# A change to a kernel

A Trainium2 kernel in Tile for eight cores. Each change is traced through the code before it is run; then its result is given, and at the end why.

## The inputs

From the reference program:

~~~python
kernel_name = 'mk_prb_d2_jaxref_r8_1374e3'
~~~

The reference program's inputs, by name, type and shape, before any split over the cores:

~~~text
L0_attn_x: bfloat16 [32, 256, 128]
L0_attn_W_qkv: bfloat16 [128, 384]
L0_attn_W_out: bfloat16 [128, 128]
L0_ffn_router_w: bfloat16 [64, 128]
L0_ffn_e_bias: bfloat16 [64]
L0_ffn_Wg: bfloat16 [64, 128, 64]
L0_ffn_Wu: bfloat16 [64, 128, 64]
L0_ffn_Wd: bfloat16 [64, 64, 128]
L0_ffn_SWg: bfloat16 [128, 128]
L0_ffn_SWu: bfloat16 [128, 128]
L0_ffn_SWd: bfloat16 [128, 128]
L1_attn_Wq: bfloat16 [128, 128]
L1_attn_bq: bfloat16 [128]
L1_attn_Wk: bfloat16 [128, 128]
L1_attn_bk: bfloat16 [128]
L1_attn_Wv: bfloat16 [128, 128]
L1_attn_bv: bfloat16 [128]
L1_attn_Wm1: bfloat16 [256, 128]
L1_attn_bm1: bfloat16 [128]
L1_attn_Wm2: bfloat16 [128, 128]
L1_attn_bm2: bfloat16 [128]
L1_attn_Wo: bfloat16 [256, 128]
L1_attn_bo: bfloat16 [128]
L1_ffn_gate_w: bfloat16 [8, 128]
L1_ffn_w1: bfloat16 [8, 256, 128]
L1_ffn_w2: bfloat16 [8, 128, 256]
L1_ffn_w3: bfloat16 [8, 256, 128]
~~~

## The kernel

This version passes the check below.

~~~python
import contextlib
import numpy as np
import ml_dtypes
import concourse.bass as bass
import concourse.tile as tile
from concourse import mybir
BF = mybir.dt.bfloat16
HF = mybir.dt.float16
I32 = mybir.dt.int32
U16 = mybir.dt.uint16
F32 = mybir.dt.float32
ACT = mybir.ActivationFunctionType
ALU = mybir.AluOpType
AX = mybir.AxisListType
def input_shard_spec():
    eight = (("core_a", "core_b", "hbm"), None, None)
    return {"L0_attn_x": eight, "L0_ffn_Wg": eight, "L0_ffn_Wu": eight, "L0_ffn_Wd": eight,
            "L1_ffn_w1": eight, "L1_ffn_w2": eight, "L1_ffn_w3": eight}
def _constants():
    P = np.arange(128)
    ident = np.eye(128, dtype=np.float32)
    blk = (P[:, None] // 8 == P[None, :] // 8).astype(np.float32)
    M2 = np.arange(256)
    caus = np.concatenate([np.where(M2[None, :] > 2 * P[:, None] + a, -1e30, 0.0) for a in range(2)], 1).astype(np.float32)
    inv = (1.0 / 500000.0 ** (np.arange(0, 8, 2, dtype=np.float32) / 8)).astype(np.float32)
    t = np.arange(256, dtype=np.float32)
    fr = t[:, None] * inv[None, :]
    emb = np.concatenate([fr, fr], -1)
    cos, sin = np.cos(emb), np.sin(emb)
    sc = 8.0 ** -0.5
    order = np.concatenate([2 * P, 2 * P + 1])
    cosq = np.tile(cos[order].T, (16, 1)) * sc
    sinq = np.tile(sin[order].T, (16, 1)) * sc
    ctk = cos.reshape(128, 16)
    stk = sin.reshape(128, 16)
    blkc = (P[:, None] // 8 == np.arange(16)[None, :]).astype(np.float32)
    cat = np.concatenate([ident, blk, blkc, cosq, sinq, ctk, stk], 1).astype(np.float16)
    E = np.arange(64)
    same = (E[:, None] % 2 == E[None, :] % 2).astype(np.float32)
    lower = same * (E[None, :] < E[:, None])
    rows = E[None, :].repeat(64, 0)
    cols = np.stack([32.0 * E, 64.0 * (E // 2), E % 2], 1)
    sort = np.concatenate([same, lower, cols, rows], 1).astype(np.float16)
    return np.concatenate([ident, caus], 1).astype(ml_dtypes.bfloat16), cat, sort
def kernel(tc, ins, outs):
    nc = tc.nc
    V, S, G, T, SY = nc.vector, nc.scalar, nc.gpsimd, nc.tensor, nc.sync
    out = outs[0]
    cb_np, ch_np, cs_np = _constants()
    constb = nc.inline_tensor(cb_np, name="kconstb")
    consth = nc.inline_tensor(ch_np, name="kconsth")
    consts_ = nc.inline_tensor(cs_np, name="kconsts")
    NCONST = ch_np.shape[1]
    coef_dr = nc.dram_tensor("coef_dr", [2, 64, 512], HF)
    gate_dr = nc.dram_tensor("gate_dr", [8, 1024], HF)
    ET = mybir.EngineType
    MAIN = 20
    CH = 4
    with (
        tc.tile_pool(name="w", bufs=1) as wp,
        tc.tile_pool(name="a", bufs=1) as ap_,
        tc.tile_pool(name="r", bufs=2) as rp,
        tc.tile_pool(name="r4", bufs=7) as r4,
        tc.tile_pool(name="cbp", bufs=7) as cbp,
        tc.tile_pool(name="pmp", bufs=1) as pmp,
        tc.tile_pool(name="bp", bufs=3) as bp,
        tc.tile_pool(name="ps", bufs=6, space=bass.MemoryType.PSUM) as pp,
        tc.tile_pool(name="pa", bufs=1, space=bass.MemoryType.PSUM) as pa,
    ):
        cnt = [0]
        def ps(shape=(128, 512), dt=F32):
            cnt[0] += 1
            return pp.tile(list(shape), dt, tag="ps", name=f"ps{cnt[0]}")
        def st(pool, shape, dt=HF, name=None, tag=None):
            cnt[0] += 1
            kw = {"tag": tag} if tag else {}
            return pool.tile(list(shape), dt, name=name or f"t{cnt[0]}", **kw)
        S.preload_act_table_set("natural_log_exp_and_others")
        x_sb = st(wp, [128, 8, 128], BF, name="x_sb")
        xr = ins["L0_attn_x"][:, :, :].rearrange("b (p h) d -> p b (h d)", p=128)
        cbf = st(wp, [128, 640], BF, name="cbf")
        rw_sb = st(wp, [64, 128], BF, name="rw_sb")
        eb_sb = st(wp, [128, 64], BF, name="eb_sb")
        ebc = st(wp, [64, 1], BF, name="ebc")
        csr = st(wp, [64, cs_np.shape[1]], name="csr")
        wqkv = st(wp, [128, 384], BF, name="wqkv")
        cst = st(wp, [128, NCONST], name="cst")
        SY.dma_start(out=x_sb[:, 0:4, :].rearrange("p (b h) d -> p b (h d)", b=2), in_=xr[:, 0:2, :])
        S.dma_start(out=ebc[:], in_=ins["L0_ffn_e_bias"][:].unsqueeze(1))
        SY.dma_start(out=rw_sb[:], in_=ins["L0_ffn_router_w"][:, :])
        S.dma_start(out=cbf[:, 0:128], in_=constb[:, 0:128])
        SY.dma_start(out=eb_sb[:], in_=ins["L0_ffn_e_bias"][:].unsqueeze(0).to_broadcast([128, 64]))
        S.dma_start(out=csr[:], in_=consts_[:, :])
        SY.dma_start(out=x_sb[:, 4:8, :].rearrange("p (b h) d -> p b (h d)", b=2), in_=xr[:, 2:4, :])
        swg, swu, swd = (st(wp, [128, 128], BF, name=n) for n in ("swg", "swu", "swd"))
        wout = st(wp, [128, 128], BF, name="wout")
        wg, wu = (st(bp, [128, 64, 64], BF, tag="big", name=n) for n in ("wg", "wu"))
        wd = st(bp, [128, 32, 128], BF, tag="big", name="wd")
        wsh = [st(wp, [128, 512], BF, name=f"wsh{k}") for k in range(3)]
        bcol = st(wp, [128, 4], BF, name="bcol")
        bo_sb = st(wp, [1, 128], BF, name="bo_sb")
        gw_sb = st(wp, [8, 128], BF, name="gw_sb")
        sq = {}
        for n in ("Wq", "Wk", "Wv", "Wm2"):
            sq[n] = st(wp, [128, 128], BF, name=n)
        for n in ("Wm1", "Wo"):
            sq[n] = st(wp, [128, 2, 128], BF, name=n)
        def mid_loads():
            SY.dma_start(out=swg[:], in_=ins["L0_ffn_SWg"][:, :])
            SY.dma_start(out=swu[:], in_=ins["L0_ffn_SWu"][:, :])
            SY.dma_start(out=swd[:], in_=ins["L0_ffn_SWd"][:, :])
            SY.dma_start(out=wout[:], in_=ins["L0_attn_W_out"][:, :])
        def late_loads():
            SY.dma_start(out=cbf[:, 128:640], in_=constb[:, 128:640])
            SY.dma_start(out=gw_sb[:], in_=ins["L1_ffn_gate_w"][:, :])
            for n in ("Wq", "Wk", "Wv", "Wm2"):
                SY.dma_start(out=sq[n][:], in_=ins["L1_attn_" + n][:, :])
            for n in ("Wm1", "Wo"):
                SY.dma_start(out=sq[n][:], in_=ins["L1_attn_" + n][:, :].rearrange("(a p) d -> p a d", p=128))
            for j, n in enumerate(("bq", "bv", "bm1", "bm2")):
                SY.dma_start(out=bcol[:, j:j + 1], in_=ins["L1_attn_" + n][:].unsqueeze(1))
            SY.dma_start(out=bo_sb[:], in_=ins["L1_attn_bo"][:].unsqueeze(0))
        l1rs = st(wp, [128, 1536], BF, name="l1rs", tag="l1rs")
        l1raw = l1rs[:, 0:768].rearrange("p (k f) -> p k f", k=3)
        l1sh = l1rs[:, 768:1536]
        l1w = st(wp, [128, 8, 768], BF, name="l1w")
        def l1_loads():
            for k, n in enumerate(("w1", "w3")):
                SY.dma_start(out=l1raw[:, k, :], in_=ins["L1_ffn_" + n][0, :, :].rearrange("(p a) d -> p (a d)", a=2))
            SY.dma_start(out=l1raw[:, 2, :], in_=ins["L1_ffn_w2"][0, :, :])
        def l1_transpose():
            p = ps((128, 6, 128), BF)
            for q in range(6):
                k, aa = q // 2, q % 2
                T.transpose(p[:, q, :], l1raw[:, k, 128 * aa:128 * aa + 128] if k < 2 else l1raw[:, 2, aa::2], ident)
            S.copy(l1sh, p[:].rearrange("p q f -> p (q f)"))
        def l1_gather():
            with tc.collective(replica_groups=[list(range(8))], shared_outs=[l1w[:]], sems=1) as cc:
                (recv,) = cc.sems
                cc.remote_dma_broadcast_einops(l1w[:], l1sh, remote_sem=recv, repeat="R p f -> S p R f")
                cc.wait_inc(recv, 16, acquire=[l1w[:]])
        def l1_w(e, k, aa):
            return l1w[:, e, 256 * k + 128 * aa:256 * k + 128 * aa + 128]
        ident = cbf[:, 0:128]
        caus = cbf[:, 128:640]
        idh = cst[:, 0:128]
        blkc = cst[:, 128:272]
        cosq = cst[:, 272:528]
        sinq = cst[:, 528:784]
        ctk = cst[:, 784:800].rearrange("p (a j) -> p a j", a=2)
        stk = cst[:, 800:816].rearrange("p (a j) -> p a j", a=2)
        same, lower = csr[:, 0:64], csr[:, 64:128]
        ecol, dcol, parc = csr[:, 128:129], csr[:, 129:130], csr[:, 130:131]
        iota64 = csr[:, 131:195]
        def load_shards():
            for k, n in enumerate(("Wg", "Wu")):
                SY.dma_start(out=wsh[k][:].rearrange("p (e i) -> p e i", e=8), in_=ins["L0_ffn_" + n][:, :, :].rearrange("e h i -> h e i"))
            SY.dma_start(out=wsh[2][:].rearrange("p (s h) -> p s h", s=4), in_=ins["L0_ffn_Wd"][:, :, :].rearrange("(s b) i h -> (b i) s h", b=2))
            SY.dma_start(out=cst[:], in_=consth[:, :])
            SY.dma_start(out=wqkv[:], in_=ins["L0_attn_W_qkv"][:, :])
        def gather_weights(k):
            full = (wg, wu, wd)[k][:].rearrange("p a b -> p (a b)").rearrange("p (r f) -> p r f", r=8)
            with tc.collective(replica_groups=[list(range(8))], shared_outs=[full], sems=1) as cc:
                (recv,) = cc.sems
                cc.remote_dma_broadcast_einops(full, wsh[k][:], remote_sem=recv, repeat="R p f -> S p R f")
                cc.wait_inc(recv, 16, acquire=[full])
        load_shards()
        for k in range(3):
            gather_weights(k)
        accs = [pa.tile([128, 4, 128], F32, name=f"acc{z}") for z in range(2)]
        zrow = st(wp, [1, 640], BF, name="zrow")
        G.memset(zrow[:], 0.0)
        ones1 = st(wp, [1, 128], name="ones1")
        G.memset(ones1[:], 1.0)
        onec = st(wp, [128, 1], name="onec")
        G.memset(onec[:], 1.0)
        epsc = st(wp, [128, 4], F32, name="epsc")
        G.memset(epsc[:, 2:3], -1e-6)
        G.memset(epsc[:, 3:4], 1e-6)
        G.memset(epsc[:, 0:1], 1e-5)
        G.memset(epsc[:, 1:2], -1.0)
        def accmm(i, lhsT, rhs):
            return T.matmul(accs[i // 4][:, i % 4, :], lhsT, rhs, start=False, stop=True, skip_group_check=True)
        for hb in range(2):
            T.matmul(accs[hb][:], zrow[:, 512:640], zrow[:, 0:512], start=True, stop=True, skip_group_check=True)
        rst = st(ap_, [64, 6], F32, name="rst")
        rmv = st(ap_, [64, 2], F32, name="rmv")
        V.bn_stats(rst[:], rw_sb[:])
        V.bn_aggr(rmv[:], rst[:])
        rwh, rwl = st(ap_, [64, 128], BF, name="rwh"), st(ap_, [64, 128], BF, name="rwl")
        V.tensor_scalar(rwh[:], rw_sb[:], rmv[:, 0:1], None, ALU.subtract)
        V.scalar_tensor_tensor(rwl[:], rw_sb[:], rmv[:, 0:1], rwh[:], ALU.subtract, ALU.subtract)
        p = ps((128, 2, 64), BF)
        T.transpose(p[:, 0, :], rwh[:], ident[0:64, 0:64])
        T.transpose(p[:, 1, :], rwl[:], ident[0:64, 0:64])
        rwT = st(ap_, [128, 2, 64], BF, name="rwT")
        S.copy(rwT[:], p[:])
        stt = st(ap_, [128, 8, 6], F32, name="bst")
        mv = st(ap_, [128, 8, 2], F32, name="mv")
        rstd = st(ap_, [128, 8], F32, name="rstd")
        lnv = st(ap_, [128, 8], F32, name="lnv")
        nmr = st(ap_, [128, 8], F32, name="nmr")
        nrs = st(ap_, [128, 8], F32, name="nrs")
        xn = st(ap_, [128, 8, 128], name="xn")
        xT = st(ap_, [128, 8, 128], BF, name="xT")
        xnT = st(ap_, [128, 1024], name="xnT")
        for hb in range(2):
            i4 = slice(4 * hb, 4 * hb + 4)
            p = ps((128, 4, 128), BF)
            for i in range(4 * hb, 4 * hb + 4):
                T.transpose(p[:, i - 4 * hb, :], x_sb[:, i, :], ident)
            S.copy(xT[:, i4, :], p[:])
        plog = ps((128, 8, 64))
        def ln0a(hb):
            i4 = slice(4 * hb, 4 * hb + 4)
            R4 = range(4 * hb, 4 * hb + 4)
            for i in R4:
                V.bn_stats(stt[:, i, :], x_sb[:, i, :])
            for i in R4:
                V.bn_aggr(mv[:, i, :], stt[:, i:i + 1, :])
            S.activation(lnv[:, i4], mv[:, i4, 1], ACT.Ln, bias=epsc[:, 0:1])
            S.activation(rstd[:, i4], lnv[:, i4], ACT.Exp, scale=-0.5)
            V.tensor_scalar(nrs[:, i4], rstd[:, i4], -1.0, None, ALU.mult)
            for i in R4:
                for j in range(2):
                    T.matmul(plog[:, i, :], xT[:, i, :], rwT[:, j, :], start=(j == 0), stop=(j == 1))
        def ln0b(hb, act):
            i4 = slice(4 * hb, 4 * hb + 4)
            R4 = range(4 * hb, 4 * hb + 4)
            V.tensor_tensor(nmr[:, i4], nrs[:, i4], mv[:, i4, 0], ALU.mult)
            for i in R4:
                if i % 4 < act:
                    S.activation(xn[:, i, :], x_sb[:, i, :], ACT.Identity, bias=nmr[:, i:i + 1], scale=rstd[:, i:i + 1])
                else:
                    V.tensor_scalar(xn[:, i, :], x_sb[:, i, :], mv[:, i, 0:1], rstd[:, i:i + 1], ALU.subtract, ALU.mult)
            p = ps((128, 4, 128), HF)
            for i in R4:
                T.transpose(p[:, i - 4 * hb, :], xn[:, i, :], idh)
            S.copy(xnT[:, 512 * hb:512 * hb + 512], p[:].rearrange("p a b -> p (a b)"))
        perm = idx = rrow = None
        def rank_experts():
            nonlocal perm, idx, rrow
            ebf = st(wp, [64, 1], F32, name="ebf")
            V.tensor_copy(ebf[:], ebc[:])
            parf = st(wp, [64, 1], F32, name="parf")
            V.tensor_copy(parf[:], parc)
            rk = st(wp, [64, 2], F32, name="rk")
            tmpr = st(wp, [64, 2, 64], name="tmpr")
            V.scalar_tensor_tensor(tmpr[:, 0, :], eb_sb[0:64, :], ebf[:], same, ALU.is_gt, ALU.mult, accum_out=rk[:, 0:1])
            V.scalar_tensor_tensor(tmpr[:, 1, :], eb_sb[0:64, :], ebf[:], lower, ALU.is_equal, ALU.mult, accum_out=rk[:, 1:2])
            rank = st(wp, [64, 1], F32, name="rank")
            V.tensor_tensor(rank[:], rk[:, 0:1], rk[:, 1:2], ALU.add)
            slotv = st(wp, [64, 1], F32, name="slotv")
            V.scalar_tensor_tensor(slotv[:], rank[:], 2.0, parf[:], ALU.mult, ALU.add)
            rank1 = st(wp, [64, 1], name="rank1")
            V.tensor_scalar(rank1[:], rank[:], 1.0, None, ALU.add)
            perm = st(wp, [64, 64], name="perm")
            V.tensor_scalar(perm[:], iota64, slotv[:], None, ALU.is_equal)
            yield
            pg_ = st(wp, [64, 4, 8, 16], name="pg_")
            S.copy(pg_[:], perm[:].rearrange("p (c j) -> p c j", c=4).unsqueeze(2).to_broadcast([64, 4, 8, 16]))
            pd_ = st(wp, [64, 2, 2, 4, 16], name="pd_")
            for b in range(2):
                S.copy(pd_[:, :, b, :, :], perm[:].rearrange("p (k s b) -> p k s b", k=2, b=2)[:, :, :, b].unsqueeze(2).to_broadcast([64, 2, 4, 16]))
            pidx = ps((128, 6))
            for c in range(4):
                T.matmul(pidx[:, c:c + 1], pg_[:, c, :, :].rearrange("p g j -> p (g j)"), ecol, start=True, stop=True)
            for c in range(2):
                T.matmul(pidx[:, 4 + c:5 + c], pd_[:, c, :, :, :].rearrange("p b g j -> p (b g j)"), dcol, start=True, stop=True)
            prow = ps((1, 64))
            T.matmul(prow[:], rank1[:], idh[0:64, 0:64], start=True, stop=True)
            yield
            idx = st(wp, [128, 4, 2], U16, name="idx")
            V.tensor_copy(idx[:, 0:2, :].rearrange("p a b -> p (a b)"), pidx[:, 0:4])
            V.tensor_copy(idx[:, 2:4, 0], pidx[:, 4:6])
            V.tensor_scalar(idx[:, 2:4, 1], pidx[:, 4:6], 32.0, None, ALU.add)
            rrow = st(wp, [1, 64], F32, name="rrow")
            V.tensor_copy(rrow[:], prow[:])
            yield
        ws = [[None] * 2 for _ in range(3)]
        def sort_weights(k, q):
            raw = (wg, wu, wd)[k]
            t = st(wp, [128, 32, 64], BF, name=f"ws{k}{q}")
            ws[k][q] = t
            r_ = raw[:].bitcast(F32)
            if k == 2:
                r_ = r_.rearrange("p s (q d) -> p (s q) d", q=2)
            G.indirect_copy(t[:].bitcast(F32), r_, idx[:, (2 if k == 2 else 0) + q, :], True)
        def pair_w(s):
            q, j = s // 16, s % 16
            return (ws[0][q][:, 2 * j:2 * j + 2, :].rearrange("p a b -> p (a b)"),
                    ws[1][q][:, 2 * j:2 * j + 2, :].rearrange("p a b -> p (a b)"),
                    ws[2][q][:].rearrange("p (q s) d -> p s q d", q=2)[:, j, :, :])
        coefs, coefTs, kreg = [], [None, None], [None, None]
        def router(hb):
            i4 = slice(4 * hb, 4 * hb + 4)
            sc = st(rp, [128, 4, 64], F32, tag="sc")
            for j in range(4):
                S.activation(sc[:, j, :], plog[:, 4 * hb + j, :], ACT.Exp, scale=nrs[:, 4 * hb + j:4 * hb + j + 1])
            S.activation(sc[:], sc[:], ACT.Ln, bias=1.0)
            S.activation(sc[:], sc[:], ACT.Exp, scale=-1.0)
            yield
            sfc = st(rp, [128, 4, 64], F32, tag="sfc")
            V.tensor_tensor(sfc[:], sc[:], eb_sb[:].unsqueeze(1).to_broadcast([128, 4, 64]), ALU.add)
            yield
            sv = sfc[:].rearrange("p t (g k) -> p (t g) k", k=8)
            h4, l4 = st(rp, [128, 32, 4], F32, tag="h4"), st(rp, [128, 32, 4], F32, tag="l4")
            V.tensor_tensor(h4[:], sv[:, :, 0:4], sv[:, :, 4:8], ALU.max)
            yield
            V.tensor_tensor(l4[:], sv[:, :, 0:4], sv[:, :, 4:8], ALU.min)
            yield
            h2, l2 = st(rp, [128, 32, 2], F32, tag="rh2"), st(rp, [128, 32, 2], F32, tag="rl2")
            V.tensor_tensor(h2[:], h4[:, :, 0:2], h4[:, :, 2:4], ALU.min)
            yield
            V.tensor_tensor(l2[:], l4[:, :, 0:2], l4[:, :, 2:4], ALU.max)
            yield
            V.tensor_tensor(l2[:], l2[:], h2[:], ALU.max)
            yield
            V.tensor_tensor(h2[:], h4[:, :, 0:2], h4[:, :, 2:4], ALU.max)
            yield
            g1, g2 = st(rp, [128, 32], F32, tag="g1"), st(rp, [128, 32], F32, tag="g2")
            V.tensor_tensor(g1[:], h2[:, :, 0], h2[:, :, 1], ALU.min)
            yield
            V.tensor_tensor(g2[:], l2[:, :, 0], l2[:, :, 1], ALU.max)
            yield
            V.tensor_tensor(g2[:], g2[:], g1[:], ALU.max)
            yield
            V.tensor_tensor(g1[:], h2[:, :, 0], h2[:, :, 1], ALU.max)
            yield
            gs = st(rp, [128, 4, 8], F32, tag="gs")
            V.tensor_tensor(gs[:].rearrange("p t g -> p (t g)"), g1[:], g2[:], ALU.add)
            yield
            gm8 = st(rp, [128, 4, 8], F32, tag="gm8")
            for j in range(4):
                V.max(gm8[:, j, :], gs[:, j, :])
            yield
            gmask = st(rp, [128, 32], F32, tag="gmask")
            V.tensor_tensor(gmask[:].rearrange("p (t g) -> p t g", g=8), gs[:], gm8[:, :, 3:4].to_broadcast([128, 4, 8]), ALU.is_ge)
            yield
            V.tensor_tensor(sv, sv, gmask[:].unsqueeze(2).to_broadcast([128, 32, 8]), ALU.mult)
            yield
            em8 = st(rp, [128, 4, 8], F32, tag="em8")
            rep = st(rp, [128, 4, 64], F32, tag="rep")
            ssum = st(rp, [128, 4], F32, tag="ssum")
            for j in range(4):
                V.max(em8[:, j, :], sfc[:, j, :])
            yield
            for j in range(4):
                V.match_replace(rep[:, j, :], em8[:, j, :], sfc[:, j, :], -1e30)
            yield
            for j in range(4):
                V.scalar_tensor_tensor(sc[:, j, :], rep[:, j, :], -1e29, sc[:, j, :], ALU.is_le, ALU.mult, accum_out=ssum[:, j:j + 1])
            yield
            V.tensor_scalar(ssum[:], ssum[:], 1e-20, 0.4, ALU.add, ALU.mult)
            yield
            V.reciprocal(ssum[:], ssum[:])
            yield
            coef = st(rp, [128, 4, 64], tag="coef")
            V.tensor_tensor(coef[:], sc[:], ssum[:].unsqueeze(2).to_broadcast([128, 4, 64]), ALU.mult)
            yield
            p = ps((64, 4, 128), HF)
            for j in range(4):
                T.transpose(p[:, j, :], coef[:, j, :], idh)
            pk = ps((1, 64))
            for j in range(4):
                T.matmul(pk[:], onec[:], coef[:, j, :], start=(j == 0), stop=(j == 3))
            ct = st(ap_, [64, 512], name=f"coefT{hb}")
            S.copy(ct[:], p[:].rearrange("p a b -> p (a b)"))
            coefTs[hb] = ct
            kv_ = st(rp, [1, 64], F32, tag="kv_")
            V.scalar_tensor_tensor(kv_[:], pk[:], 0.0, rrow[:], ALU.is_gt, ALU.mult)
            km = st(rp, [1, 1], F32, tag="km")
            V.tensor_reduce(km[:], kv_[:], AX.X, ALU.max)
            ki = st(ap_, [1, 1], I32, name=f"ki{hb}")
            V.tensor_copy(ki[:], km[:])
            kreg[hb] = ki
            yield
        cbt = {}
        def cb_view(hb, s):
            return cbt[(hb, s // CH)][:, s % CH, :]
        def cb_load(eng, hb, c0, n, dst):
            for b in range(2):
                src = coef_dr[hb, :, :].rearrange("(s b) t -> b s t", b=2)[b, c0:c0 + n, :].unsqueeze(0).to_broadcast([64, n, 512])
                eng.dma_start(out=dst[64 * b:64 * b + 64, 0:n, :], in_=src)
        def coef_dma(hb):
            p = ps((64, 512))
            T.matmul(p[:], perm[:], coefTs[hb][:], start=True, stop=True)
            cs_ = st(ap_, [64, 512], name=f"coefS{hb}")
            S.copy(cs_[:], p[:])
            SY.dma_start(out=coef_dr[hb, :, :], in_=cs_[:])
        def cb_main(hb, lo, hi):
            for c in range(lo, hi):
                t = cbt[(hb, c)] = st(cbp, [128, CH, 512], tag="cb", name=f"cb{hb}{c}")
                cb_load(SY, hb, CH * c, CH, t)
        wrot = st(ap_, [128, 256], BF, name="wrot")
        a = wrot[:].rearrange("p (h j) -> p h j", j=8)
        bsrc = wqkv[:, 0:256].rearrange("p (h j) -> p h j", j=8)
        G.tensor_scalar(a[:, :, 0:4], bsrc[:, :, 4:8], -1.0, None, ALU.mult)
        G.tensor_copy(a[:, :, 4:8], bsrc[:, :, 0:4])
        kf = st(ap_, [128, 2, 8, 128], name="kf")
        vo = st(ap_, [128, 8, 144], name="vo")
        G.memset(vo[:, :, 128:144], 1.0)
        qf = st(ap_, [128, 2, 1024], name="qf")
        lastexp = [None]
        def feat(fe, fr, u1, u2, tags):
            x0 = st(rp, [128, 512], tag=tags[0])
            V.tensor_tensor(x0[:], u1[:], u2[:], ALU.add)
            xm = st(rp, [128, 512], tag=tags[1])
            V.tensor_scalar(xm[:], x0[:], 0.0, None, ALU.min)
            lastexp[0] = S.activation(fe, xm[:], ACT.Exp)
            S.activation(fr, x0[:], ACT.Relu)
        def attn0(hb):
            i4 = slice(4 * hb, 4 * hb + 4)
            pk, pkr, pv = ps((128, 4, 128)), ps((128, 4, 128)), ps((128, 4, 128))
            for j in range(4):
                i = 4 * hb + j
                lt = xnT[:, 128 * i:128 * i + 128]
                T.matmul(pk[:, j, :], lt, wqkv[:, 128:256], start=True, stop=True)
                T.matmul(pkr[:, j, :], lt, wrot[:, 128:256], start=True, stop=True)
                T.matmul(pv[:, j, :], lt, wqkv[:, 256:384], start=True, stop=True)
            S.copy(vo[:, i4, 0:128], pv[:])
            pq, pqr = ps(), ps()
            T.matmul(pq[:], wqkv[:, 0:128], xnT[:, 512 * hb:512 * hb + 512], start=True, stop=True)
            T.matmul(pqr[:], wrot[:, 0:128], xnT[:, 512 * hb:512 * hb + 512], start=True, stop=True)
            yield
            t1, t2 = st(rp, [128, 512], tag="rt1"), st(rp, [128, 512], tag="rt2")
            for tt, pz, tb in ((t1, pk, ctk), (t2, pkr, stk)):
                for b2 in range(2):
                    V.tensor_tensor(
                        tt[:, 256 * b2:256 * b2 + 256].rearrange("p (a h j) -> p a h j", a=2, j=8),
                        pz[:, 2 * b2:2 * b2 + 2, :].rearrange("p a (h j) -> p a h j", j=8),
                        tb.unsqueeze(2).to_broadcast([128, 2, 16, 8]), ALU.mult)
            yield
            feat(*(kf[:, z, i4, :].rearrange("p a b -> p (a b)") for z in range(2)), t1, t2, ("rx0", "rex"))
            t1, t2 = st(rp, [128, 512], tag="rt1"), st(rp, [128, 512], tag="rt2")
            for tt, pz, tb in ((t1, pq, cosq), (t2, pqr, sinq)):
                V.tensor_tensor(tt[:].rearrange("p (b t) -> p b t", b=2), pz[:].rearrange("p (b t) -> p b t", b=2),
                                tb.unsqueeze(1).to_broadcast([128, 2, 256]), ALU.mult)
            yield
            feat(*(qf[:, z, 512 * hb:512 * hb + 512] for z in range(2)), t1, t2, ("sg", "onT"))
            yield
        def attn0_tail(hb):
            pkv = ps((128, 2, 144))
            for b2 in range(2):
                for j in range(4):
                    i = 4 * hb + 2 * b2 + j // 2
                    T.matmul(pkv[:, b2, :], kf[:, j % 2, i, :], vo[:, i, :], start=(j == 0), stop=(j == 3))
            kvm = st(rp, [128, 2, 144], tag="kvm")
            V.tensor_tensor(kvm[:], pkv[:], blkc.unsqueeze(1).to_broadcast([128, 2, 144]), ALU.mult)
            yield
            yield
            pn, pd = ps((128, 4, 128)), ps((128, 4, 16))
            for dst, cols in ((pd, slice(128, 144)), (pn, slice(0, 128))):
                for j in range(4):
                    for z in range(2):
                        qs = qf[:, z, 512 * hb + 128 * j:512 * hb + 128 * j + 128]
                        T.matmul(dst[:, j, :], qs, kvm[:, j // 2, cols], start=(z == 0), stop=(z == 1))
            dm = st(rp, [128, 4, 16], F32, tag="dm")
            V.tensor_scalar(dm[:], pd[:], 1e-6, None, ALU.max)
            V.reciprocal(dm[:], dm[:])
            yield
            on = st(rp, [128, 4, 128], tag="on")
            V.tensor_tensor(on[:].rearrange("p a (h j) -> p a h j", j=8), pn[:].rearrange("p a (h j) -> p a h j", j=8),
                            dm[:].unsqueeze(3).to_broadcast([128, 4, 16, 8]), ALU.mult)
            yield
            yield
            p = ps((128, 4, 128), HF)
            for j in range(4):
                T.transpose(p[:, j, :], on[:, j, :], idh)
            onT = st(rp, [128, 4, 128], tag="onT")
            S.copy(onT[:], p[:])
            yield
            yield
            for j in range(4):
                accmm(4 * hb + j, onT[:, j, :], wout[:])
            yield
        mulc = [0]
        lastmm, lastb, lastcm = [None], [None], [None]
        def behind(last, f):
            if last[0] is None:
                f()
            else:
                with tc.issue_after(last[0]):
                    f()
        def mul_eng(frac):
            mulc[0] += frac
            if mulc[0] >= 1:
                mulc[0] -= 1
                return G
            return V
        class Unit:
            def __init__(self, w, rhs, base, cbv=None, frac=0.0, nat=False, pre=None, ev=False):
                self.w, self.rhs, self.base, self.cbv, self.frac, self.nat, self.pre, self.ev = w, rhs, base, cbv, frac, nat, pre, ev
            def a1(self):
                if self.pre:
                    self.pre()
                lg, lu, self.wd = self.w()
                rg, ru = self.rhs()
                pg, pu = ps(), ps()
                T.matmul(pg[:], lg, rg, start=True, stop=True)
                lastmm[0] = T.matmul(pu[:], lu, ru, start=True, stop=True).ins
                sg = st(rp, [128, 512], tag="sg")
                S.activation(sg[:], pg[:], ACT.Silu)
                if self.ev:
                    u16 = st(rp, [128, 512], tag="u16")
                    S.copy(u16[:], pu[:])
                    pu = u16
                self.pu, self.sg = pu, sg
            def a2(self):
                self.h = st(r4, [128, 512], tag="h")
                V.tensor_tensor(self.h[:], self.pu[:], self.sg[:], ALU.mult)
            def a3(self):
                if self.cbv is not None:
                    h2_ = st(r4, [128, 512], tag="h2")
                    eng = mul_eng(self.frac)
                    m = eng.tensor_tensor(h2_[:], self.h[:], self.cbv(), ALU.mult)
                    if eng is V:
                        lastcm[0] = m.ins
                    self.h = h2_
            def b(self):
                lastb[0] = unit_b(self.h, self.wd, self.base, self.nat)
        def unit_b(h, wdn, base, nat=False):
            for j in range(4):
                c0 = 256 * (j // 2) + j % 2
                m = accmm(base + j, h[:, c0:256 * (j // 2) + 256:2] if nat else h[:, 128 * j:128 * j + 128], wdn)
            return m.ins
        def xh(hb):
            return xnT[:, 512 * hb:512 * hb + 512]
        def shared0(hb):
            return Unit(lambda: (swg[:], swu[:], swd[:]), lambda: (xh(hb), xh(hb)), 4 * hb)
        def routed0(hb, s, cbv, frac, ev=False):
            return Unit(lambda: pair_w(s), lambda: (xh(hb), xh(hb)), 4 * hb, cbv, frac, ev=ev)
        def step(fillers):
            while fillers:
                try:
                    hp = fillers[0].__name__ in ("ln1", "gate")
                    with tc.high_priority() if hp else contextlib.nullcontext():
                        with tc.issue_after(lastmm[0]) if lastmm[0] is not None else contextlib.nullcontext():
                            next(fillers[0])
                    return
                except StopIteration:
                    fillers.pop(0)
        def drain(fillers):
            while fillers:
                step(fillers)
        carry = []
        def pipe(unit, pend, lag=5):
            pend.append(unit)
            if pend[-1]:
                behind(lastb, pend[-1].a1)
            if len(pend) > 1 and pend[-2]:
                behind(lastcm, pend[-2].a2)
            if len(pend) > 2 and pend[-3]:
                pend[-3].a3()
            if len(pend) > lag:
                u = pend.pop(0)
                if u:
                    u.b()
        def run_units(units, fillers=(), rest=True, flush=True, pend=None):
            pend = carry if pend is None else pend
            lists = [f if isinstance(f, list) else [f] for f in fillers]
            lastmm[0] = lastb[0] = lastcm[0] = None
            for u in units:
                pipe(u, pend)
                for f in lists:
                    step(f)
            if flush:
                while any(pend):
                    pipe(None, pend)
                    for f in lists:
                        step(f)
                pend.clear()
            if rest:
                for f in lists:
                    drain(f)
        cxx = st(wp, [128, CH, 512], name="cxx")
        sgx, hx = st(wp, [128, 512], name="sgx"), st(wp, [128, 512], name="hx")
        def chunks(hb):
            n = kreg[hb]
            K = nc.values_load(n[0:1, 0:1], min_val=0, max_val=32, engines=[ET.PE, ET.Activation, ET.DVE, ET.Pool])
            pgx, pux = ps(), ps()
            def extra(c0):
                if c0 >= 32:
                    return
                with tc.If(K > c0):
                    cb_load(G, hb, c0, CH, cxx)
                    for s in range(c0, c0 + CH):
                        lg, lu, ld = pair_w(s)
                        T.matmul(pgx[:], lg, xh(hb), start=True, stop=True)
                        T.matmul(pux[:], lu, xh(hb), start=True, stop=True)
                        S.activation(sgx[:], pgx[:], ACT.Silu)
                        V.tensor_tensor(hx[:], pux[:], sgx[:], ALU.mult)
                        V.tensor_tensor(hx[:], hx[:], cxx[:, s - c0, :], ALU.mult)
                        unit_b(hx, ld, 4 * hb)
                    extra(c0 + CH)
            extra(MAIN)
        sqT = fold = bqk = bm1f = bh = bl = gwT = None
        def prep_small():
            nonlocal sqT, fold, bqk, bm1f, bh, bl, gwT
            p = ps((128, 4, 128), BF)
            for j, n in enumerate(("Wq", "Wk", "Wv", "Wm2")):
                T.transpose(p[:, j, :], sq[n][:], ident)
            yield
            sqT = st(wp, [128, 4, 128], BF, name="sqT")
            S.copy(sqT[:], p[:])
            p = ps((128, 4, 128))
            T.matmul(p[:, 0, :], sqT[:, 0, :], sqT[:, 1, :], start=True, stop=True)
            T.matmul(p[:, 1, :], sqT[:, 2, :], sq["Wo"][:, 1, :], start=True, stop=True)
            T.matmul(p[:, 2, :], sqT[:, 3, :], sq["Wo"][:, 0, :], start=True, stop=True)
            T.matmul(p[:, 3, 0:1], sqT[:, 1, :], bcol[:, 0:1], start=True, stop=True)
            yield
            fold = st(wp, [128, 3, 128], name="fold")
            S.copy(fold[:, 0:2, :], p[:, 0:2, :])
            S.mul(fold[:, 2, :], p[:, 2, :], 0.25)
            bqk = st(wp, [128, 1], F32, name="bqk")
            V.tensor_copy(bqk[:], p[:, 3, 0:1])
            bm1f = st(wp, [128, 1], F32, name="bm1f")
            V.tensor_copy(bm1f[:], bcol[:, 2:3])
            p = ps((1, 128))
            T.matmul(p[:], bcol[:, 3:4], sq["Wo"][:, 0, :], start=True, stop=False)
            T.matmul(p[:], bcol[:, 1:2], sq["Wo"][:, 1, :], start=False, stop=False)
            T.matmul(p[:], ones1[:, 0:1], bo_sb[:], start=False, stop=True)
            bh, bl = st(wp, [1, 128], name="bh"), st(wp, [1, 128], name="bl")
            V.tensor_copy(bh[:], p[:])
            V.tensor_tensor(bl[:], p[:], bh[:], ALU.subtract)
            p = ps((128, 8), BF)
            T.transpose(p[:], gw_sb[:], ident[0:8, 0:8])
            gwT = st(wp, [128, 8], BF, name="gwT")
            V.tensor_copy(gwT[:], p[:])
            yield
        x1T = st(ap_, [128, 4, 260], name="x1T")
        G.memset(x1T[:, :, 0:4], 0.0)
        xn1 = st(ap_, [128, 8, 128], name="xn1")
        mhalf = st(wp, [128, 4], F32, name="mhalf")
        G.memset(mhalf[:], -0.5)
        def x1tile(i):
            return x1T[:, i // 2, 4 + i % 2:260:2]
        def x1half(hb, w=0):
            return x1T[:, 2 * hb:2 * hb + 2, 4 - w:260 - w]
        def ln1(hb):
            acc = accs[hb]
            st1 = st(rp, [128, 4, 6], F32, tag="st1")
            mv1 = st(rp, [128, 4, 2], F32, tag="mv1")
            for _ in range(4 if hb == 0 else 2):
                yield
            for i in range(4):
                V.bn_stats(st1[:, i, :], acc[:, i, :])
            for i in range(4):
                V.bn_aggr(mv1[:, i, :], st1[:, i:i + 1, :])
            ve = st(rp, [128, 4], F32, tag="ve")
            V.tensor_scalar(ve[:], mv1[:, :, 1], 1e-5, None, ALU.add)
            ngm = st(rp, [128, 4], F32, tag="ngm")
            V.tensor_scalar(ngm[:], mv1[:, :, 0], -1.0, None, ALU.mult)
            rs1 = st(rp, [128, 4], F32, tag="rs1")
            G.tensor_tensor(rs1[:], ve[:], mhalf[:], ALU.pow)
            nb1 = st(rp, [128, 4], F32, tag="nb1")
            G.tensor_tensor(nb1[:], ngm[:], rs1[:], ALU.mult)
            yield
            for i in range(4):
                S.activation(xn1[:, 4 * hb + i, :], acc[:, i, :], ACT.Identity, bias=nb1[:, i:i + 1], scale=rs1[:, i:i + 1])
            yield
            yield
            p = ps((128, 4, 128), HF)
            for j in range(4):
                T.transpose(p[:, j, :], xn1[:, 4 * hb + j, :], idh)
            S.copy(x1T[:, 2 * hb:2 * hb + 2, 4:260].rearrange("p b (c t) -> p b t c", t=2), p[:].rearrange("p (b t) c -> p b t c", b=2))
        gbs = [None, None]
        def gate(hb):
            pgt = ps((128, 4, 8))
            for i in range(4):
                T.matmul(pgt[:, i, :], x1tile(4 * hb + i), gwT[:], start=True, stop=True)
            yield
            lg = pgt
            gm = st(rp, [128, 4, 8], F32, tag="gm")
            for i in range(4):
                V.max(gm[:, i, :], lg[:, i, :])
            th = st(rp, [128, 4], F32, tag="th")
            V.tensor_tensor(th[:], gm[:, :, 1], gm[:, :, 0], ALU.subtract)
            S.activation(th[:], th[:], ACT.Tanh, scale=0.5)
            yield
            w2_ = st(rp, [128, 4], F32, tag="w2_")
            V.tensor_scalar(w2_[:], th[:], 0.5, 0.5, ALU.mult, ALU.add)
            c1 = st(rp, [128, 4, 8], F32, tag="c1")
            c2 = st(rp, [128, 4, 8], F32, tag="c2")
            V.tensor_tensor(c1[:], lg[:], gm[:, :, 0:1].to_broadcast([128, 4, 8]), ALU.is_ge)
            V.tensor_tensor(c1[:], c1[:], th[:].unsqueeze(2).to_broadcast([128, 4, 8]), ALU.mult)
            V.tensor_tensor(c2[:], lg[:], gm[:, :, 1:2].to_broadcast([128, 4, 8]), ALU.is_ge)
            V.tensor_tensor(c2[:], c2[:], w2_[:].unsqueeze(2).to_broadcast([128, 4, 8]), ALU.mult)
            gwt = st(rp, [128, 4, 8], tag="gwt")
            V.tensor_tensor(gwt[:], c2[:], c1[:], ALU.subtract)
            yield
            p = ps((8, 4, 128), HF)
            for i in range(4):
                T.transpose(p[:, i, :], gwt[:, i, :], idh)
            gT = st(rp, [8, 512], tag="gT")
            V.tensor_copy(gT[:].rearrange("p (b c t) -> p b t c", b=2, t=2), p[:].rearrange("p (b t) c -> p b t c", b=2))
            gbs[hb] = st(bp, [128, 8, 512], tag="big", name=f"gb{hb}")
            SY.dma_start(out=gate_dr[:, 512 * hb:512 * hb + 512], in_=gT[:])
            for c in range(2):
                SY.dma_start(out=gbs[hb][:, 4 * c:4 * c + 4, :],
                             in_=gate_dr[4 * c:4 * c + 4, 512 * hb:512 * hb + 512].unsqueeze(0).to_broadcast([128, 4, 512]))
        isd = float(1.0 / np.sqrt(128.0))
        qp = st(ap_, [128, 1024], name="qp")
        vp = st(ap_, [128, 8, 128], name="vp")
        def attn1(hb):
            p = ps()
            T.matmul(p[:], fold[:, 0, :], x1half(hb), start=True, stop=True)
            S.activation(qp[:, 512 * hb:512 * hb + 512], p[:], ACT.Identity, bias=bqk[:])
            p = ps((128, 4, 128))
            for j in range(4):
                b, c = 2 * hb + j // 2, j % 2
                T.matmul(p[:, j, :], x1T[:, b, 4 + 128 * c:132 + 128 * c], fold[:, 1, :], start=True, stop=True)
            S.copy(vp[:, 4 * hb:4 * hb + 4, :], p[:])
            yield
            yield
            m8 = st(rp, [128, 4, 8], F32, tag="m8")
            regs = []
            for b in (2 * hb, 2 * hb + 1):
                psc = ps((128, 2, 256))
                for a in range(2):
                    rg = psc[:, a, :]
                    T.matmul(rg, qp[:, 256 * b + a:256 * b + 256:2], x1T[:, b, 4:260], start=True, stop=False, skip_group_check=True)
                    T.matmul(rg, ident, caus[:, 256 * a:256 * a + 256], start=False, stop=True, skip_group_check=True)
                    regs.append(rg)
            for k_, rg in enumerate(regs):
                V.max(m8[:, k_, :], rg)
            yield
            nm = st(rp, [128, 4], F32, tag="nm")
            V.tensor_scalar(nm[:], m8[:, :, 0], -isd, None, ALU.mult)
            yield
            exs, rsum = [], st(rp, [128, 4], F32, tag="rsum")
            for k_, rg in enumerate(regs):
                ex = st(rp, [128, 256], F32, tag=("rt1", "rt2", "rx0", "rx1")[k_])
                S.activation(ex[:], rg, ACT.Exp, bias=nm[:, k_:k_ + 1], scale=isd)
                exs.append(ex)
            pbs = []
            yield
            for k_, rg in enumerate(regs):
                V.scalar_tensor_tensor(exs[k_][:], rg, m8[:, k_, 7:8], exs[k_][:], ALU.is_ge, ALU.mult, accum_out=rsum[:, k_:k_ + 1])
            V.reciprocal(rsum[:], rsum[:])
            yield
            for bb in range(2):
                pb = st(rp, [128, 2, 256], tag="rex")
                for a in range(2):
                    k_ = 2 * bb + a
                    V.tensor_scalar(pb[:, a, :], exs[k_][:], rsum[:, k_:k_ + 1], None, ALU.mult)
                pbs.append(pb)
            yield
            yield
            for bb in range(2):
                b = 2 * hb + bb
                p = ps((128, 2, 2, 128), HF)
                for a in range(2):
                    for c in range(2):
                        T.transpose(p[:, a, c, :], pbs[bb][:, a, 128 * c:128 * c + 128], idh)
                pT = st(rp, [128, 2, 2, 128], tag="kvm")
                S.copy(pT[:], p[:])
                pbs[bb] = pT
            yield
            yield
            for bb in range(2):
                b = 2 * hb + bb
                for a in range(2):
                    for c in range(2):
                        accmm(2 * b + a, pbs[bb][:, a, c, :], vp[:, 2 * b + c, :])
            yield
            for z in (bh, bl):
                T.matmul(accs[hb][:], ones1[:], z[:].unsqueeze(1).to_broadcast([1, 4, 128]), start=False, stop=True, skip_group_check=True)
            yield
        lBs = []
        def local1(hb):
            if not lBs:
                lBs.append(st(wp, [128, 4, 260], name="lB", tag="l1rs"))
                G.memset(lBs[0][:, :, 0:4], 0.0)
            lB = lBs[0]
            pA, pB = ps(), ps()
            T.matmul(pA[:], sq["Wm1"][:, 0, :], x1half(hb), start=True, stop=True)
            T.matmul(pB[:], sq["Wm1"][:, 1, :], x1half(hb), start=True, stop=True)
            lA = st(rp, [128, 2, 256], tag="u16")
            S.activation(lA[:], pA[:].rearrange("p (b t) -> p b t", b=2), ACT.Identity, bias=bm1f[:])
            S.copy(lB[:, 2 * hb:2 * hb + 2, 4:260], pB[:].rearrange("p (b t) -> p b t", b=2))
            yield
            yield
            zs, sws = {}, {}
            for n in range(1, 12):
                if n <= 4:
                    zs[n] = st(r4, [128, 2, 256], tag="h2")
                    G.tensor_tensor(zs[n][:], lA[:], lB[:, 2 * hb:2 * hb + 2, 4 - n:260 - n], ALU.add)
                if n - 3 in zs:
                    sws[n - 3] = st(r4, [128, 512], tag="h2")
                    S.activation(sws[n - 3][:], zs[n - 3][:].rearrange("p b t -> p (b t)"), ACT.Silu)
                if n - 7 in sws:
                    unit_b(sws[n - 7], fold[:, 2, :], 4 * hb, True)
                yield
        def gather(hb):
            y = st(ap_, [128, 4, 128], BF, name=f"y{hb}")
            V.tensor_copy(y[:], accs[hb][:])
            every = st(bp, [128, 8, 512], BF, tag="big", name=f"every{hb}")
            with tc.collective(replica_groups=[list(range(8))], shared_outs=[every[:]], sems=1) as cc:
                (recv,) = cc.sems
                cc.remote_dma_broadcast_einops(every[:], y[:].rearrange("p a b -> p (a b)"), remote_sem=recv, repeat="R p f -> S p R f")
                cc.wait_inc(recv, 16, acquire=[every[:]])
            ov = out[:, :, :].rearrange("(r z b) (p h) d -> z p r b (h d)", z=2, b=2, p=128)
            for r in range(8):
                SY.dma_start(out=ov[hb][:, r, :, :], in_=every[:, r, :].rearrange("p (b d) -> p b d", b=2))
        def alternate(*gs):
            gs = list(gs)
            while gs:
                for g in list(gs):
                    try:
                        next(g)
                    except StopIteration:
                        gs.remove(g)
        PAD = {ET.Pool}
        def wait(n):
            for _ in range(n):
                yield
        allxc = [{}, {}]
        def mkxc(hb, e, eng):
                xcs = allxc[hb]
                if e < 8 and e not in xcs:
                    xc = st(r4, [128, 2, 256], tag="xc")
                    eng.tensor_tensor(xc[:], x1half(hb), gbs[hb][:, e, :].rearrange("p (b t) -> p b t", b=2), ALU.mult)
                    xcs[e] = xc
        def moe1(hb, pool_from):
            xcs = allxc[hb]
            def mk(e, aa):
                def pre():
                    for z in range(3):
                        mkxc(hb, e + z, V if (e + z) % 2 == pool_from else G)
                return Unit(lambda: (l1_w(e, 0, aa), l1_w(e, 1, aa), l1_w(e, 2, aa)), lambda: (x1half(hb), xcs[e][:]),
                            4 * hb, nat=True, pre=pre if aa == 0 else None)
            return [mk(e, aa) for e in range(8) for aa in range(2)]
        with tc.manual_schedule(engines=PAD):
            ln0a(0)
            rk_ = rank_experts()
            next(rk_)
            r0, r1 = router(0), router(1)
            next(r0)
            ln0a(1)
            next(rk_)
            next(r1)
            ln0b(0, 4)
            next(rk_)
            a0, a1 = attn0(0), attn0(1)
            l1_loads()
            l1_transpose()
            for _ in range(6):
                next(r0)
            ln0b(1, 4)
            next(a0)
            for q in range(2):
                for k in range(3):
                    sort_weights(k, q)
            l1_gather()
            drain([r0])
            coef_dma(0)
            mid_loads()
            cb_main(0, 0, 5)
            for i in range(8):
                accmm(i, xT[:, i, :], ident)
            next(a1)
            alternate(a0, a1)
            late_loads()
            def route1():
                yield from r1
                coef_dma(1)
                cb_main(1, 0, 2)
                yield
            rt = [route1()]
            with tc.issue_after(lastexp[0].ins):
                run_units([shared0(0), shared0(1)] + [routed0(0, s, (lambda s=s: cb_view(0, s)), 0.6 if s > 4 else 0.0, s % 3 == 0) for s in range(MAIN)],
                          [[attn0_tail(0), attn0_tail(1), prep_small()], rt, rt], flush=False)
        cb_main(1, 2, 5)
        chunks(0)
        def pre_xc(hb, n):
            for _ in range(n):
                yield
            for e in range(3):
                mkxc(hb, e, V)
                yield
        f0 = [ln1(0), gate(0), attn1(0)]
        g0 = [wait(16), pre_xc(0, 0), local1(0)]
        with tc.manual_schedule(engines=PAD):
            run_units([routed0(1, s, (lambda s=s: cb_view(1, s)), (0.4 if s < 8 else 0.6) if s < 16 else 0.0) for s in range(MAIN)], [f0, g0], rest=False, flush=False)
            m0 = moe1(0, 1)
            run_units(m0[:3], [f0, g0], rest=False, flush=False)
        chunks(1)
        f1 = [ln1(1), gate(1), pre_xc(1, 3), attn1(1)]
        g1 = [wait(9), local1(1)]
        with tc.manual_schedule(engines=PAD):
            run_units(m0[3:], [f0, g0, f1, g1], rest=False, flush=True)
            drain(f0)
            drain(g0)
        gather(0)
        with tc.manual_schedule(engines=PAD):
            run_units(moe1(1, 1), [f1, g1])
        gather(1)
~~~

## The check

Each version is built for the chip and then run in the instruction-level simulator with its race detector on. The run must end, and the outputs must be finite and agree with the reference within bounds. A version can fail by a data race, a semaphore race, a deadlock, NaN or inf, wrong values, a read of memory that it has not written, or a refusal by the build. The simulator fills memory that was never written with NaN and refuses most reads of bytes that still belong to an earlier tile. Tile gives a tile its slot at its first write; tiles of one tag take their slots in the order in which the code first writes them, while other ready work may be reordered; a deadlock over slots is found when the kernel is built.

## Change 1, to the kernel above

~~~diff
--- before.py
+++ after.py
@@ -258,10 +258,10 @@
             V.tensor_scalar(perm[:], iota64, slotv[:], None, ALU.is_equal)
             yield
             pg_ = st(wp, [64, 4, 8, 16], name="pg_")
-            S.copy(pg_[:], perm[:].rearrange("p (c j) -> p c j", c=4).unsqueeze(2).to_broadcast([64, 4, 8, 16]))
+            V.tensor_copy(pg_[:], perm[:].rearrange("p (c j) -> p c j", c=4).unsqueeze(2).to_broadcast([64, 4, 8, 16]))
             pd_ = st(wp, [64, 2, 2, 4, 16], name="pd_")
             for b in range(2):
-                S.copy(pd_[:, :, b, :, :], perm[:].rearrange("p (k s b) -> p k s b", k=2, b=2)[:, :, :, b].unsqueeze(2).to_broadcast([64, 2, 4, 16]))
+                V.tensor_copy(pd_[:, :, b, :, :], perm[:].rearrange("p (k s b) -> p k s b", k=2, b=2)[:, :, :, b].unsqueeze(2).to_broadcast([64, 2, 4, 16]))
             pidx = ps((128, 6))
             for c in range(4):
                 T.matmul(pidx[:, c:c + 1], pg_[:, c, :, :].rearrange("p g j -> p (g j)"), ecol, start=True, stop=True)
@@ -844,7 +844,6 @@
             next(rk_)
             a0, a1 = attn0(0), attn0(1)
             l1_loads()
-            l1_transpose()
             for _ in range(6):
                 next(r0)
             ln0b(1, 4)
@@ -852,6 +851,7 @@
             for q in range(2):
                 for k in range(3):
                     sort_weights(k, q)
+            l1_transpose()
             l1_gather()
             drain([r0])
             coef_dma(0)
~~~

### Trace

1. The hunks. Hunk one: in `rank_experts`, the single `S.copy` into `pg_` and the two into `pd_` become `V.tensor_copy`; buffers `perm` (fp16 [64,64]), `pg_` and `pd_`, all SBUF, pool `wp`, no new tag or size. Hunks two and three: the `l1_transpose()` call moves from between `l1_loads()` and the six `next(r0)` to after the `sort_weights` loop, just before `l1_gather()`; it touches one "ps" PSUM tile, `l1raw`, `l1sh` and `ident`.

2. Are the new Vector operands legal? `pg_[:]` is [64,4,8,16]. Its source is `perm` viewed as (c j) with c=4, j=16, plus a zero-step dimension of 8: also [64,4,8,16], three free dimensions. For b=0 and b=1, `pd_[:, :, b, :, :]` is [64,2,4,16] with k step 128 elements, g step 16, s step 1. The source has k step 32, g step 0, s step 2, starting at b. Indices run to 32+30+1=63, inside the row. All are fp16 SBUF at 2-byte aligned starts, partition dimension first, on partitions 0–63. Input and output are different tiles, so the overlap hazard of two-port copies does not arise.

3. Do the values change? `perm` holds 0 or 1 from `is_equal`. Vector computes in fp32 and an fp16 to fp16 copy of 0 and 1 is exact. `pidx` therefore receives the same sums.

4. Who orders the Vector reads of `perm`? Its writer is now on the same engine: `V.tensor_scalar(perm[:], iota64, slotv[:], None, ALU.is_equal)`. The Trainium skill's VectorE page warns that queue order alone does not make a same-engine read after write safe. Here both accesses are to the pool tile `perm`, outside any critical section, so Tile tracks the dependency and emits the wait. The reads of `pg_` and `pd_` by `T.matmul(pidx...)` are likewise tracked across engines, now from Vector instead of Scalar.

5. Neighbours of the new Vector instructions: one input each, so none has two SBUF inputs in differing quadrants, and none is the hanging kind itself. The preceding operations with `ebf`, `same`, `slotv` all start at partition 0. The shared port with GpSimd can only delay.

6. Does moving the transpose break producer order? Writers: `l1_loads()` still precedes it and fills `l1raw`. The transpose writes `p`, `S.copy(l1sh, p...)` writes `l1sh`, and `l1_gather()` comes immediately after and broadcasts `l1sh`. Nothing between the old and new place reads `l1sh`. The later user of tag "l1rs", `lB`, is first written in `local1`, well after the gather.

7. PSUM slots: can the new position deadlock? Tag "ps" has six slots. `plog` has its last readers in `next(r1)`, and `pidx`, `prow` in the third `next(rk_)`, both before. `ln0b(1, 4)` writes one tile, freed by its `S.copy` into `xnT`. `next(a0)` writes `pk`, `pkr`, `pv`, `pq`, `pqr`; `pv` is freed by `S.copy(vo[:, i4, 0:128], pv[:])`. The other four are held until the multiplications in a later `next(a0)`. So the transpose tile finds at most four lasting holders and takes the fifth slot; its [128,6,128] bf16 shape is 1536 bytes, one bank. `S.copy(l1sh...)` frees it with no further input.

8. The following allocations: `drain([r0])` needs the transposed `p` and `pk`, with four held that makes six, provided the l1 tile is freed, which step 7 shows. `coef_dma(0)` then takes one after those are released. `next(a1)` wants five more; `pk` and `pkr` of `a0` must be released by Vector work written later, but that work needs only those tiles and constants, so it can be issued ahead while PE is held. The move leaves this picture unchanged, since the l1 tile is gone by then.

9. Does the Pool order close a cycle? `tc.manual_schedule(engines=PAD)` fixes Pool order: six `indirect_copy`, then the `l1_gather` work, the same as before. The `a0` tiles ahead of the l1 tile need `wrot`, written by Pool before this block. No `a0` tile, nor the transpose, needs `sort_weights` output or `l1w`. Thus Pool can wait for `l1sh` while PE and Scalar finish it. All eight cores run the same order, so the remote receive of 16 is still met, and the collective in `l1_gather` is unaltered.

10. PSUM bank conflict: the l1 tile is a live tile with its own bank, so its transposes and Scalar copy meet no other engine there unordered.

11. Weighing: no fault was found. The riskiest new point is the l1 tile's slot behind `a0`'s five; the copy of `pv` together with the independent `S.copy(l1sh, p...)` closes it. The forecast is that the version passes.

Verdict before the run: it passes the check (chance of passing: 94 in 100).

### Result

The version passed the check.

## Why change 1 passed

A near version read memory that it had not written, or went out of bounds:

~~~text
concourse.bass_interp.WorkerFailure: Worker process crashed during simulation: 1 (exit code 1), 2 (exit code 1), 3 (exit code 1), 5 (exit code 1), 6 (exit code 1), 7 (exit code 1), 8 (exit code 1)
Worker 1 raised RuntimeError: Attempt to read data for sbuf tensor l1rs_156 (id: 33) accessed memory that's uninitialized
(The other workers' errors are in this exception's `raised`, and on stderr.)
~~~

From that version to this one:

~~~diff
--- before.py
+++ after.py
@@ -852,4 +852,5 @@
                 for k in range(3):
                     sort_weights(k, q)
+            l1_transpose()
             l1_gather()
             drain([r0])
@@ -860,5 +861,4 @@
                 accmm(i, xT[:, i, :], ident)
             next(a1)
-            l1_transpose()
             alternate(a0, a1)
             late_loads()
~~~

The place most easily broken is the order between the write of `l1sh` and the broadcast that reads it. `l1sh` is the upper half, `l1rs[:, 768:1536]`, of a tile whose lower half `l1_loads()` fills by DMA. Only `S.copy(l1sh, p[:].rearrange("p q f -> p (q f)"))` in `l1_transpose()` writes the upper half, and `cc.remote_dma_broadcast_einops(l1w[:], l1sh, ...)` in `l1_gather()` reads it.

Tile derives dependencies from accesses in the order in which the code traces them, so the copy must be written before the broadcast. Here `l1_transpose()` stands directly above `l1_gather()`, and the broadcast waits for the copy.

In the near version `l1_transpose()` stood after `next(a1)`, below `l1_gather()`. The broadcast then had no earlier writer of `l1sh` to wait for, and the later copy could only be ordered after that read. The message reports a read of uninitialized memory in `l1rs_156`. It names the tile but not the instruction, yet the broadcast is the only reader of the unwritten half: the transposes read `l1raw`, which `l1_loads()` fills in both versions, while a broadcast with `repeat=` is a push, in which each core sends from its own `l1sh`. The place of the `l1_transpose()` call is all that differs from the version that passed. The rule comes from the code and the tile dependency tracking, confirmed by the message. The Scalar-to-Vector hunk does not bear on it.

On a chip. No chip run of this version is shown, and a pass in the simulator leaves that open.

The trace in hindsight. The forecast was right. Step 6 decided it: the loads, the transpose with its copy, then the gather, with no reader of `l1sh` between the old and new place.

No step of the trace is found false.

The slot counts stand: `next(a0)` writes five tiles, `pv` is freed by its copy, four stay, and the transpose takes a fifth of six. The pass settles the doubts of steps 7 to 9 over slots and the Pool order in the simulator. Step 8's view that the Vector work can issue ahead leans on the scheduler.

To carry over. When a call that fills a collective's source is moved, check that the write is still traced before the broadcast that reads it; in straight code without a manual dependency, Tile orders a read only behind writes already written above it.
